# A change to a kernel

A Trainium2 kernel in raw Bass. Each change is traced through the code before it is run; then its result is given, and at the end why.

## The kernel

This version passes the check below. Parts that the changes do not touch are left out, as marked.

~~~python
from contextlib import ExitStack
import concourse.bass as bass
from concourse import mybir
F32 = mybir.dt.float32
F32R = mybir.dt.float32r
BF16 = mybir.dt.bfloat16
ALU = mybir.AluOpType
ACT = mybir.ActivationFunctionType
AX_X = mybir.AxisListType.X
def early_fusion(nc, x, txt, tok_W, tok_b, Win, bin_, Wout, bout, A, Bm, Cm, Dm,
                 gate_w, gate_b, w1, b1, w2, b2, gamma, beta,
                 Wq, bq, Wk, bk, Wv, bv, Wu, bu,
                 U_i, V_i, b_i, U_c, V_c, b_c, U_o, V_o, b_o, out):
    NB, TX, D, NF = x.shape
    TT = txt.shape[1]
    T = TX + TT
    NM = T // 2
    NK = NM // 2
    TOK = T * NB
    L = A.shape[0]
    HD = tok_W.shape[0]
    E, _, F = w1.shape
# ... lines 23 to 26 left out
    CH = 8
    NC = NM // CH
    KC = 4
    NJ = NK // KC
    QM = 4
    NQ = NM // QM
    RB = 32
    NR = T // RB
    GA = 16
    NG = NR * NB // GA
    WBW = T // 2 + T - 1
    assert NB == 64 and D == 64 and F == 128 and T % 4 == 0 and NK % KC == 0
    with ExitStack() as ctx:
        def sb(name, shape, dt=F32):
            return ctx.enter_context(nc.sbuf_tensor(name, shape, dt))
        def sem(name):
            return ctx.enter_context(nc.semaphore(name))
        H = sb("H", [128, NM, D])
        X = sb("X", [128, NM, D])
        UT = sb("UT", [128, NK, 2, D])
        UF = sb("UF", [128, NK, 128])
        Y1 = sb("Y1", [128, NM * D])
        Y2 = sb("Y2", [128, NM * D])
        XC = sb("XC", [128, NM * D])
        BIG = sb("BIG", [128, 32 * D * NF])
# ... lines 52 to 57 stand in the diff
        ii = sb("ii", [128, D], F32R)
        o128 = sb("o128", [128, 128])
        cD = sb("cD", [128, 1])
        mhalf = sb("mhalf", [128, 64])
        wtok = sb("wtok", [128, NF + 1])
        wm = sb("wm", [128, NF + 1])
        bds = sb("bds", [128, L + 2, 128])
        bdt = sb("bdt", [128, L + 2, 128])
        binr = sb("binr", [128, D])
        boutr = sb("boutr", [128, D])
        Am = sb("Am", [D, 2, L, D])
        Am2 = sb("Am2", [D, 2, L, D])
        Cs = sb("Cs", [D, L, D])
        Gk = sb("Gk", [D, L, T])
        BB = sb("BB", [D, L, 2, D])
        WB = sb("WB", [128, L, WBW + 1])
        scr = sb("scr", [128, 1])
        lnab = sb("lnab", [128, L, 2])
        Cx = sb("Cx", [128, T])
        st = sb("st", [128, 4, NM])
# ... lines 78 to 83 left out
        gs = sb("gs", [128, 8, NM])
# ... lines 85 to 87 left out
        bet = sb("bet", [128, D])
# ... lines 89 to 102 left out
        def S(name):
            if name not in sems:
                sems[name] = sem(name)
            return sems[name]
# ... lines 107 to 117 left out
        XF = XD[0:D + 1, :]
        CW = 1024
        bdf = [t[:, :, :].rearrange("p a c -> p (a c)") for t in (bds, bdt)]
        Xcen, Xsqr, Xnrm = [t.rearrange("p (m d) -> p m d", d=D) for t in (bdf[0][:, 0:512], bdf[1][:, 0:512], Y1[:, 2560:3072])]
        XFc = XF.rearrange("p (c k a t) -> p c k a t", c=NC, a=2, t=128)
        AO = XD
        XA = BIG[:, 2048:2048 + TOK]
        XAb = XA.rearrange("p (b t) -> p b t", t=T)
# ... lines 126 to 149 left out
        def ssm_scale(pool, l, j):
# ... lines 151 to 153 left out
            pool.tensor_tensor(st[:, 3, sj], st[:, 2, sj], mhalf[:, 0:KC * 2], ALU.pow).then_inc(S("s_r"), 1)
            pool.wait_ge(S("s_r"), n + 1)
            pool.tensor_tensor(ssm_cols(UT, j).rearrange("p (a d) -> p a d", d=D),
                               XC[:, j * 512:j * 512 + 512].rearrange("p (a d) -> p a d", d=D),
                               st[:, 3, sj].unsqueeze(2).to_broadcast([128, KC * 2, D]), ALU.mult).then_inc(S("s_un"), 1)
        def ssm_cols(t, j):
            return t[:, j * KC:(j + 1) * KC, :, :].rearrange("p k h d -> p (k h d)")
        def ln_dve(dve, p, src, ready, order=range(NC), between=None):
            def front(i, c):
# ... lines 163 to 165 left out
                dve.tensor_reduce(st[:, 0, sc], src[:, sc, :], AX_X, ALU.add).then_inc(S("ln_s"), 1)
                dve.wait_ge(S("ln_s"), n)
                dve.scalar_tensor_tensor(XC[:, c * 512:c * 512 + 512].rearrange("p (a d) -> p a d", d=D),
                                         st[:, 0, sc].unsqueeze(2).to_broadcast([128, CH, D]), -1.0 / D, src[:, sc, :],
                                         ALU.mult, ALU.add).then_inc(S("ln_c"), 1)
            def back(i, c):
# ... lines 172 to 174 left out
                dve.tensor_reduce(st[:, 2, sc], Y2[:, c * 512:c * 512 + 512].rearrange("p (a d) -> p a d", d=D),
                                  AX_X, ALU.add).then_inc(S("ln_v0"), 1)
                dve.wait_ge(S("ln_v0"), n)
                dve.tensor_scalar(st[:, 2, sc], st[:, 2, sc], 1.0 / D, EPS, ALU.mult, ALU.add).then_inc(S("ln_v"), 1)
# ... lines 179 to 185 left out
        def ln_act(act, p, order=range(NC), between=None):
            for i, c in enumerate(order):
                act.wait_ge(S("ln_c"), p * NC + i + 1)
# ... lines 189 to 191 left out
        def ln_pool(pool, p, dst, order=range(NC)):
            for i, c in enumerate(order):
# ... lines 194 to 196 left out
                pool.tensor_tensor(st[:, 3, sc], st[:, 2, sc], mhalf[:, 0:CH], ALU.pow).then_inc(S("ln_r"), 1)
                pool.wait_ge(S("ln_r"), n)
                pool.tensor_tensor(dst(c), XC[:, c * 512:c * 512 + 512].rearrange("p (a d) -> p a d", d=D),
                                   st[:, 3, sc].unsqueeze(2).to_broadcast([128, CH, D]), ALU.mult).then_inc(S("ln_o"), 1)
# ... lines 201 to 208 left out
        nsq = (T - 1).bit_length() - 1
# ... lines 210 to 219 left out
        def xs_pe(pe, lnp, after):
            for c in range(NC):
# ... lines 222 to 224 left out
                for k in range(4):
                    last = pe.transpose(PS[:, 4 + c % 2, k * 128:k * 128 + 128],
                                        X[:, c * CH + 2 * k:c * CH + 2 * k + 2, :].rearrange("p m d -> p (m d)"), ident[:, :])
# ... lines 228 to 249 left out
        GPART = ((0, 2 * CH), (2 * CH, NM))
# ... lines 251 to 263 left out
            JOBS.append(JOBS[-1] + un[3] // 4)
        LAGS = ((1, 2, 2), (2, 3, 4), (2, 3, 4))
        def due(x, us, k):
            return [u for u in us if u + LAGS[UNITS[u][0]][k] == x and (k < 2 or UNITS[u][6])]
        TAIL_DVE = {0: (2, 3), 1: (4, 5), 2: (6, 7), 3: (8, 9, 10), 4: (11, 12), 5: (13, 14)}
        TAIL_POOL = {2: ("pw0", "mu0", "ga"), 4: ("pw1", "mu1")}
        TAIL_ACT = {2: 0, 4: 1}
        EARLY = {46: ((0, 0),), 47: ((0, 1),), 91: ((4, 0),), 92: ((4, 1),), 93: ((5, 0),), 94: ((5, 1),)}
        NPR = NQ * E // 2
        AT = (3 * E - 1, NPR - 1)
        LS0 = 3 * E + 11
        XS = T // 3
        LS1 = NPR + 1
        NSLOT = LS1 + T - XS
        POOLX = NPR
        SB = [E * (j + 1) for j in range(NC)]
        LATER = dict(s0=-5, k0=-4, k1=-4, s1=2, k2=3, k3=3, k4=4, k5=4, sq0=4, k6=5, k7=5, pw0=5, mu0=6, ga=6, k8=8, k9=8, k10=9,
                     sq1=9, k11=10, k12=10, pw1=10, mu1=11, out=13, t0=14, t1=14, k13=14, k14=14)
        def settle_slot(j, p):
# ... lines 283 to 293 stand in the diff
        LAST_C = [LAST_O[-1] + 1, LAST_O[-1] + 2]
        def gate_pair(k):
            return (k + 1) % 2
        def in_unit(i, *parts):
            return [(c, p) for c in XU for p in parts if XU[c][p] == i]
        def settling(g, *parts):
            return [(j, p) for j in range(NC) for p in parts if settle_slot(j, p) == g and (j < NC - 1 or p in ("s0", "k0", "k1"))]
        def residual(g, *parts):
            return [(c, p) for c in range(NC) for p in parts if XB[c] is not None and XB[c] + (XALONE if XB[c] >= NPR else XLATER)[p] == g]
        def step_at(g):
            return g - LS0 if LS0 <= g < LS0 + XS else g - LS1 + XS if g >= LS1 else None
        def units_of(r):
            return [u for u in range(len(UNITS)) if min(UNITS[u][0], 1) == r]
        def begins(g):
            return g == 0 or g - 1 in AT
        def pair_ends(g):
            return g in AT or g == NPR - 1
        def shared(k):
            return 4 * k < XS
        def first_unit(G):
            return [un[1] for un in UNITS].index(G)
# ... lines 315 to 323 left out
        def spread_a(u, k):
            return stat_a(u, k).unsqueeze(3).to_broadcast([128, 2, UNITS[u][3], UNITS[u][4]])
        JR2 = JOBS[[un[0] for un in UNITS].index(2)]
# ... lines 327 to 343 left out
        def _(sp):
            sp.dma_start(wtok[:, 0:NF], tok_W).then_inc(S("ld_tok"), 16)
            sp.dma_start(wtok[:, NF:NF + 1], tok_b.rearrange("(p a) -> p a", a=1)).then_inc(S("ld_tok"), 16)
            xv = x.rearrange("b (m s) i f -> s b m (i f)", s=2)
            for c in XFOLD:
                for s in range(2):
                    sp.dma_start(Xr[64 * s:64 * s + 64, c * CH:(c + 1) * CH, :],
                                 xv[s, :, c * CH:(c + 1) * CH, :]).then_inc(S("ld_x%d" % c), 16)
            tv = txt.rearrange("b (m s) d -> s b m d", s=2)
            for s in range(2):
                sp.dma_start(H[64 * s:64 * s + 64, TX // 2:NM, :], tv[s]).then_inc(S("ld_txt"), 16)
            sp.wait_ge(S("bds0"), 1)
            for s in range(2):
                r = slice(64 * s, 64 * s + 64)
                sp.dma_start(bds[r, 0, r], Win).then_inc(S("ld_bd"), 16)
                sp.dma_start(bds[r, 1:L + 1, r], Dm.rearrange("l o i -> o l i")).then_inc(S("ld_bd"), 16)
                sp.dma_start(bds[r, L + 1, r], Wout).then_inc(S("ld_bd"), 16)
            sp.dma_start(binr[:, :], bin_.rearrange("(a n) -> a n", a=1).to_broadcast([128, D])).then_inc(S("ld_bd"), 16)
            sp.dma_start(boutr[:, :], bout.rearrange("(a n) -> a n", a=1).to_broadcast([128, D])).then_inc(S("ld_bd"), 16)
            for s in range(2):
                sp.dma_start(W1f[64 * s:64 * s + 64, :, :],
                             w1.rearrange("e h f -> h e f")).then_inc(S("ld_w1"), 16)
                sp.dma_start(GWs[64 * s:64 * s + 64, :], gate_w).then_inc(S("ld_w1"), 16)
            sp.dma_start(W10, w1[:, 0, :].rearrange("(a e) f -> a e f", a=1).to_broadcast([128, E, F])).then_inc(S("ld_w1"), 16)
            sp.dma_start(gw0[:, :], gate_w[0:1, :].to_broadcast([128, E])).then_inc(S("ld_w1"), 16)
            sp.dma_start(w2s[:, :, :], w2.rearrange("e f h -> f e h")).then_inc(S("ld_moe"), 16)
            sp.wait_ge(S("b2z"), 1)
            for m in range(CH):
                sp.dma_start(b2d[m:128:CH, m, :], b2).then_inc(S("ld_moe"), 16)
            for k in range(3):
                sp.dma_start(b3[:, k, :], (bq, bk, bv)[k].rearrange("(c p) -> p c", p=128), allow_slow_non_contiguous=True).then_inc(S("ld_at"), 16)
                sp.dma_start(W3s[:, k, :], (Wq, Wk, Wv)[k]).then_inc(S("ld_at"), 16)
            sp.dma_start(bus[0:D, 0:1], bu.rearrange("(p a) -> p a", a=1)).then_inc(S("ld_at"), 16)
            sp.dma_start(Wus[:, :, :], Wu.rearrange("(c p) o -> p c o", p=128)).then_inc(S("ld_at"), 16)
            for g, (u, v, b) in enumerate(((U_i, V_i, b_i), (U_c, V_c, b_c), (U_o, V_o, b_o))):
                sp.dma_start(U3[0:D, g, :], u).then_inc(S("ld_ls"), 16)
                sp.dma_start(U3[D:D + 1, g, :], b.rearrange("(a n) -> a n", a=1)).then_inc(S("ld_ls"), 16)
                for h in range(2):
                    sp.dma_start(V3[64 * h:64 * h + 64, g, :], v).then_inc(S("ld_ls"), 16)
            for t, v, n in ((gbr, gate_b, E), (gam, gamma, D), (bet, beta, D)):
                sp.dma_start(t[:, :], v.rearrange("(a n) -> a n", a=1).to_broadcast([128, n])).then_inc(S("ld_moe"), 16)
            sp.wait_ge(S("w1c"), 2)
            for h in range(2):
                sp.dma_start(W1f[64 * h:64 * h + 1, :, :], b1.rearrange("(a e) f -> a e f", a=1)).then_inc(S("ld_b1"), 16)
# ... lines 388 to 393 stand in the diff
                elif n >= NS:
                    sp.wait_ge(S("m_x"), n - NS + 1)
                q, p = n // (E // 2), n % (E // 2)
                for h in range(2):
                    sp.dma_start(GB[64 * h:64 * h + 64, n % NS, :],
                                 gd[q // 2, 2 * p + h:2 * p + h + 1, q % 2 * 512:q % 2 * 512 + 512].to_broadcast([64, 512])).then_inc(S("gb%d" % (n % NS)), 16)
            for n in range(NQ * E // 2):
                if n == 0:
# ... lines 402 to 407 stand in the diff
                if n == 2 * E:
# ... lines 409 to 418 stand in the diff
            done = {}
            def seq(ins, name):
                done[name] = done.get(name, 0) + 1
                ins.then_inc(S(name), 1)
                pool.wait_ge(S(name), done[name])
            seq(pool.memset(bds[:, :, :], 0.0), "bds0")
            seq(pool.memset(ident[:, :], 0.0), "id0")
            seq(pool.affine_select(out=ident[:, :], in_=ident[:, :], compare_op=ALU.not_equal, fill=1.0,
                               base=0, pattern=[[-1, 128]], channel_multiplier=1), "ident")
            seq(pool.memset(o128[:, :], 1.0 / HD), "cst")
            seq(pool.memset(cD[:, :], 1.0 / D), "cst")
            seq(pool.memset(mhalf[:, :], -0.5), "cst")
            seq(pool.memset(WB[:, :, :], 0.0), "cst")
            seq(pool.memset(lnab[:, :, 0], 1.0 / D), "cst")
            seq(pool.memset(lnab[:, :, 1], EPS), "cst")
            seq(pool.memset(lnab[:, L - 1, 0:1], (1.0 + EPS) / D), "cst")
# ... lines 435 to 440 stand in the diff
                    seq(pool.memset(zo[64 * h:64 * h + 1, k:k + 1], 1.0 * k), "zo")
            seq(pool.memset(mask[:, :], 0.0), "mask")
            seq(pool.memset(valid[:, :], 1.0), "mask")
            for h in range(NP):
                r = slice(RB * h, RB * h + RB)
                seq(pool.affine_select(out=mask[r, :], in_=mask[r, :], compare_op=ALU.is_gt, fill=NEG, base=0,
                                   pattern=[[-1, RB]], channel_multiplier=1), "mask")
                seq(pool.affine_select(out=valid[r, :], in_=valid[r, :], compare_op=ALU.is_gt, fill=0.0, base=0,
                                   pattern=[[0, 1]], channel_multiplier=1), "mask")
            seq(pool.memset(maskT[:, :, :], 0.0), "mask")
            for h in range(128 // RB):
                r = slice(RB * h, RB * h + RB)
                seq(pool.affine_select(out=maskT[r, :, :], in_=maskT[r, :, :], compare_op=ALU.is_gt, fill=NEG, base=0,
                                   pattern=[[0, NP], [1, RB]], channel_multiplier=-1), "mask")
            seq(pool.memset(bus[D:128, :], 0.0), "bus0")
# ... lines 456 to 461 stand in the diff
                seq(pool.tensor_scalar(t, t, f, None, ALU.mult), "wsc")
# ... lines 463 to 478 stand in the diff
                dst = (Ygam, Ynrm)[r]
                if part[0:2] == "sq":
                    pool.wait_ge(S("ln_c"), no)
                    pool.tensor_tensor(Ysqr[:, r, :, :], Ycen[:, r, :, :], Ycen[:, r, :, :], ALU.mult).then_inc(S("ln_q"), 1)
                elif part[0:2] == "pw":
                    pool.wait_ge(S("ln_v"), no)
                    pool.tensor_tensor(st[:, 3, ln_part(r)], st[:, 2, ln_part(r)], mhalf[:, 0:CH], ALU.pow).then_inc(S("ln_r"), 1)
                elif part[0:2] == "mu":
                    pool.wait_ge(S("ln_r"), no)
                    pool.tensor_tensor(dst, Ycen[:, r, :, :], st[:, 3, ln_part(r)].unsqueeze(2).to_broadcast([128, CH, D]),
                                       ALU.mult).then_inc(S("ln_o"), 1)
                else:
                    pool.wait_ge(S("ln_o"), no)
                    pool.tensor_tensor(dst, dst, gam[:, :].unsqueeze(1).to_broadcast([128, CH, D]), ALU.mult).then_inc(S("f_g"), 1)
            def normed(c, part):
                if part == "sq":
                    pool.wait_ge(S("x_c"), c + 1)
                    pool.tensor_tensor(Xsqr, Xcen, Xcen, ALU.mult).then_inc(S("x_q"), 1)
                elif part == "pw":
                    pool.wait_ge(S("x_v"), c + 1)
                    pool.tensor_tensor(st[:, 3, x_part()], st[:, 2, x_part()], mhalf[:, 0:CH], ALU.pow).then_inc(S("x_r"), 1)
                else:
# ... lines 501 to 503 left out
                    pool.tensor_tensor(Xnrm, Xcen, st[:, 3, x_part()].unsqueeze(2).to_broadcast([128, CH, D]), ALU.mult).then_inc(S("x_o"), 1)
# ... lines 505 to 509 left out
            def attend(us):
                for u in span_of(us):
# ... lines 512 to 514 left out
                    if UNITS[us[0]][0]:
                        for part in TAIL_POOL.get(u - us[0], ()):
                            settle(NC - 1, part)
                        for c, part in in_unit(u - us[0], "pw", "mu"):
                            normed(c, part)
            ahead = POOLX
            for g in range(NSLOT):
                if begins(g) and g:
                    pool.wait_ge(S("a_z"), JOBS[units_of(AT.index(g - 1))[-1] + 1])
                if g >= POOLX and g < NPR:
                    end = min(a for a in AT[1:] + (NPR - 1,) if a >= g)
# ... lines 526 to 528 left out
                for c, part in residual(g, "pw", "mu"):
                    if part == "pw" or c not in (4, 5):
# ... lines 531 to 533 left out
                if g in AT:
                    attend(units_of(AT.index(g)))
        @block.scalar
        def _(act):
# ... lines 538 to 547 left out
            for i, c in enumerate(XFOLD):
                act.wait_ge(S("ld_x%d" % c), 32)
                act.activation(H[:, c * CH:(c + 1) * CH, :].rearrange("p m d -> p (m d)"), xcol(c, 0), ACT.Identity,
# ... lines 551 to 559 left out
            with act.Fori(0, L) as l:
# ... lines 561 to 601 left out
            def relu(n, part):
# ... lines 603 to 609 left out
                elif part == 1:
# ... lines 611 to 652 left out
            def squares(j, r):
                act.wait_ge(S("ln_c"), ln_no(j, r))
# ... lines 655 to 676 left out
            def attend(us):
                for x in span_of(us):
# ... lines 679 to 695 left out
                    for c, part in in_unit(x - 1 - us[0], "sq"):
# ... lines 697 to 700 left out
                    for c, part in in_unit(x - us[0], "c0"):
# ... lines 702 to 705 left out
            def tanh_gates(t):
# ... lines 707 to 710 left out
                else:
                    act.activation(Tb[:, t % 2, 0:2 * HN], PS[:, 2 + gate_pair(k), 2 * HN * s:2 * HN * (s + 1)], ACT.Tanh).then_inc(S("l_t"), 1)
                    act.wait_ge(S("l_vo"), t - XS + 1)
# ... lines 714 to 718 left out
            for g in range(NSLOT):
# ... lines 720 to 722 left out
                early = g < NPR and g % (E // 2) == 2 and g >= E // 2 and (g // (E // 2)) * (E // 2) - 1 not in AT
                if early:
                    product_out(g // (E // 2) - 1)
                n = g - 1 if g - 1 < NPR and not begins(g) else None
# ... lines 727 to 736 left out
                for c, part in residual(g, "c0", "sq"):
                    if part == "c0":
# ... lines 739 to 748 left out
                if pair_ends(g) and g < NPR:
# ... lines 750 to 754 left out
                if t in LAST_C:
                    last_out(LAST_C.index(t))
                if g in AT:
                    act.wait_ge(S("gdw"), 16 * NC)
                    (attend0, attend)[AT.index(g)](units_of(AT.index(g)))
        @block.vector
        def _(dve):
# ... lines 762 to 768 left out
            def krylov(i):
                m = 1 << i
                nm = min(m, T - m)
# ... lines 772 to 776 left out
            for i, c in enumerate(XFOLD):
                dve.wait_ge(S("tok0"), i + 1)
                hc = H[:, c * CH:(c + 1) * CH, :].rearrange("p m d -> p (m d)")
                for f in range(1, NF):
                    if f > 1:
                        dve.wait_ge(S("tokf"), (NF - 1) * i + f - 1)
                    dve.scalar_tensor_tensor(hc, xcol(c, f), wm[:, f:f + 1], hc, ALU.mult, ALU.add).then_inc(S("tokf"), 1)
                krylov(i)
            def ready(c):
                if c in XFOLD:
                    dve.wait_ge(S("tokf"), (NF - 1) * (XFOLD.index(c) + 1))
                else:
                    dve.wait_ge(S("ld_txt"), 32)
            ln_dve(dve, 0, H, ready, FOLD, lambda i: krylov(i + len(XFOLD)) if i + len(XFOLD) <= nsq else None)
            dve.wait_ge(S("p_w"), 1)
            dve.wait_ge(S("cst"), 8)
            pw = PS[:, 3, 0:L * T].rearrange("p (l t) -> p l t", l=L)
            dve.tensor_copy(WB[0:64, :, T // 2:T // 2 + T - 1], pw[0:64, :, 0:T - 1]).then_inc(S("p_wb"), 1)
            dve.tensor_copy(WB[64:128, :, T:T + T // 2 - 1], pw[64:128, :, 0:T // 2 - 1]).then_inc(S("p_wb"), 1)
# ... lines 796 to 798 left out
            dve.wait_ge(S("ld_bd"), 16 * 8)
            for j in range(NJ):
                dve.wait_ge(S("w_mm"), j + 1)
                dve.tensor_tensor(ssm_cols(UT, j).rearrange("p (a d) -> p a d", d=D),
                                  PS[:, j % 3, :].rearrange("p (a d) -> p a d", d=D),
                                  binr[:, :].unsqueeze(1).to_broadcast([128, KC * 2, D]), ALU.add).then_inc(S("w_u"), 1)
            with dve.Fori(0, L) as l:
                dve.wait_ge(S("s_cps"), l + 1)
                dve.tensor_copy(Cx[:, :], PS[:, 6, 0:T]).then_inc(S("s_cc"), 1)
                def back(j):
# ... lines 809 to 811 left out
                    dve.tensor_reduce(st[:, 2, sj], Y2[:, j * 512:j * 512 + 512].rearrange("p (a d) -> p a d", d=D),
                                      AX_X, ALU.add).then_inc(S("s_v0"), 1)
                    dve.wait_ge(S("s_v0"), n)
                    dve.tensor_scalar(st[:, 2, sj], st[:, 2, sj], lnab[:, bass.ds(l, 1), 0], lnab[:, bass.ds(l, 1), 1],
                                      ALU.mult, ALU.add).then_inc(S("s_v"), 1)
                for j in range(NJ):
# ... lines 818 to 826 left out
                    dve.tensor_reduce(st[:, 0, sj], y3, AX_X, ALU.add).then_inc(S("s_s"), 1)
                    dve.wait_ge(S("s_s"), n)
                    dve.scalar_tensor_tensor(XC[:, j * 512:j * 512 + 512].rearrange("p (a d) -> p a d", d=D),
                                             st[:, 0, sj].unsqueeze(2).to_broadcast([128, KC * 2, D]), -1.0 / D, y3,
                                             ALU.mult, ALU.add).then_inc(S("s_c"), 1)
                back(NJ - 1)
            dve.wait_ge(S("hb"), 1)
            for j in range(NJ):
                dve.wait_ge(S("o_mm"), j + 1)
                hv = view_km(H)[:, j * KC:(j + 1) * KC, :, :]
                dve.tensor_tensor(hv, PS[:, j % 3, :].rearrange("p (k h d) -> p k h d", h=2, d=D), hv, ALU.add).then_inc(S("o_h"), 1)
            ln_dve(dve, 1, H, lambda c: dve.wait_ge(S("o_h"), 2 * (c % (NC // 2)) + 2))
            def gate(p, k):
                a, b = GPART[p]
                n = b - a
                def tile(i):
                    return Y1[:, NM * E * i:NM * E * (i + 1)].rearrange("p (m e) -> p m e", e=E)[:, a:b, :]
                def stat(i):
                    return gs[:, i, a:b]
                def spread(i):
                    return stat(i).unsqueeze(2).to_broadcast([128, n, E])
                LG, SC, K1, K2 = tile(0), tile(1), tile(2), tile(3)
                revb = rev[:, :].unsqueeze(1).to_broadcast([128, n, E])
# ... lines 850 to 852 left out
                elif k == GEXP:
# ... lines 854 to 856 left out
                if k == 0:
                    op = dve.tensor_tensor(LG.rearrange("p (q r) e -> p q r e", r=2), lps,
                                           gbr[:, :].unsqueeze(1).unsqueeze(1).to_broadcast([128, n // 2, 2, E]), ALU.add)
                elif k in (1, 7):
                    op = dve.tensor_reduce(stat(k // 7), LG, AX_X, ALU.max)
                elif k in (2, 8):
                    op = dve.tensor_tensor(SC, LG, spread(k // 8), ALU.is_equal)
                elif k in (3, 9):
                    op = dve.tensor_tensor(SC, SC, revb, ALU.mult)
                elif k in (4, 10):
                    op = dve.tensor_reduce(stat(2), SC, AX_X, ALU.max)
                elif k in (5, 11):
                    op = dve.tensor_tensor(K1 if k == 5 else K2, revb, spread(2), ALU.is_equal)
                elif k == 6:
                    op = dve.scalar_tensor_tensor(LG, K1, -3e38, LG, ALU.mult, ALU.add)
                elif k == 12:
                    op = dve.tensor_tensor(stat(3), stat(1), stat(0), ALU.subtract)
                elif k == 13:
                    op = dve.tensor_scalar(stat(5), stat(4), 1.0, None, ALU.add)
                elif k == 14:
                    op = dve.reciprocal(stat(6), stat(5))
                elif k == 15:
                    op = dve.tensor_tensor(stat(7), stat(4), stat(6), ALU.mult)
                elif k < 18:
# ... lines 881 to 887 left out
            def weights():
# ... lines 889 to 896 left out
                for k in range(2):
                    t = slice(0, 2) if k == 0 else slice(2, 3)
                    n = (2 - k) * NP
                    dve.tensor_tensor(W3T[:, t, :, :].rearrange("p a c d -> p (a c) d"), PS[:, 6 + k, 0:n * D].rearrange("p (c d) -> p c d", d=D),
                                      s3[:, 2 * NP * k:2 * NP * k + n].unsqueeze(2).to_broadcast([128, n, D]), ALU.add).then_inc(S("W3T"), 1)
# ... lines 902 to 906 left out
                    dve.wait_ge(S("rev"), E)
                if c >= 2:
                    for k in range((0, 6, 13, 17)[c - 2], (6, 13, 17, GOPS)[c - 2]):
                        gate(0, k)
            xs_dve(dve, first_gates)
            gate(1, 0)
            def settle(j, k):
                def step(*ks):
                    return k in ks
                if step(0, 1, 2, 3):
                    q, odd = k // 2, k % 2
                    ps = PS[:, 7, :].rearrange("p (m a d) -> p m a d", a=2, d=D)[:, :, odd, :]
                    y = Ysum[:, q * QM:(q + 1) * QM, :]
                    if odd:
                        dve.wait_ge(S("mo_y"), 4 * j + k)
                        dve.tensor_tensor(y, ps, y, ALU.add).then_inc(S("mo_y"), 1)
                    else:
                        dve.wait_ge(S("mo_tp"), 2 * j + q + 1)
# ... lines 925 to 930 stand in the diff
                r = 0 if k < 8 else 1
                src = H[:, bass.ds(j * CH, CH), :] if r else Ysum
                if step(4, 9):
                    if not r:
                        dve.wait_ge(S("mo_y"), 4 * j + 4)
                    dve.tensor_reduce(st[:, 0, ln_part(r)], src, AX_X, ALU.add).then_inc(S("ln_s"), 1)
                if step(5, 10):
                    dve.wait_ge(S("ln_s"), ln_no(j, r))
                    dve.scalar_tensor_tensor(Ycen[:, r, :, :], st[:, 0, ln_part(r)].unsqueeze(2).to_broadcast([128, CH, D]), -1.0 / D,
                                             src, ALU.mult, ALU.add).then_inc(S("ln_c"), 1)
                if step(6, 11):
                    dve.wait_ge(S("ln_q"), ln_no(j, r))
                    dve.tensor_reduce(st[:, 2, ln_part(r)], Ysqr[:, r, :, :], AX_X, ALU.add).then_inc(S("ln_v0"), 1)
                if step(7, 12):
                    dve.wait_ge(S("ln_v0"), ln_no(j, r))
                    dve.tensor_scalar(st[:, 2, ln_part(r)], st[:, 2, ln_part(r)], 1.0 / D, EPS, ALU.mult, ALU.add).then_inc(S("ln_v"), 1)
                if step(13, 14):
                    a = k - 13
# ... lines 949 to 952 left out
            def weigh(n):
# ... lines 954 to 957 left out
                dve.tensor_tensor(Rb[:, n % 4, :], XD[:, q * 512:(q + 1) * 512], GB[:, n % NS, :], ALU.mult).then_inc(S("m_x"), 1)
            def bias_in(c):
                dve.wait_ge(S("b2x"), c + 1)
                xc = X[:, c * CH:(c + 1) * CH, :]
# ... lines 962 to 983 left out
            def masked(u):
# ... lines 985 to 987 left out
                dve.tensor_tensor(Pb[u % 3].rearrange("p a (q c) -> p (a q) c", q=4), PS[:, 0:2, :].rearrange("p a (q c) -> p (a q) c", q=4),
                                  maskT[:, :, :].rearrange("p h i -> p (h i)").unsqueeze(1).to_broadcast([128, 8, 128]), ALU.add).then_inc(S("st_ev"), 1)
# ... lines 990 to 1012 left out
                    if x - 2 in us:
                        z_out(x - 2, 0)
                    if x in us:
                        less_max(x)
                    if x - 2 in us:
                        z_out(x - 2, 2)
                    if x - 1 in us:
                        keys_out(x - 1)
                    if x in us and x:
                        total(x)
            def attend(us):
                for x in span_of(us):
                    if x - 1 in us:
                        total(x - 1)
                    if x in us:
                        less_max(x)
                    for u in due(x, us, 0):
                        keys_out(u)
                    for u in due(x, us, 1):
# ... lines 1032 to 1038 stand in the diff
                ps = PS[:, x_bank(c), :].rearrange("p (m a d) -> p m a d", a=2, d=D)
                hc = H[:, q * QM:(q + 1) * QM, :]
                if a == 0:
                    dve.wait_ge(S("ao_tp"), q + 1)
                else:
                    dve.wait_ge(S("a_h"), 2 * q + 1)
                dve.tensor_tensor(hc, ps[:, :, a, :], hc, ALU.add).then_inc(S("a_h"), 1)
            def norm(c, k):
                h = H[:, c * CH:(c + 1) * CH, :]
                if k == 0:
                    dve.wait_ge(S("a_h"), 4 * c + 4)
                    dve.tensor_reduce(st[:, 0, x_part()], h, AX_X, ALU.add).then_inc(S("x_s"), 1)
                if k == 1:
                    dve.wait_ge(S("x_s"), c + 1)
                    if c:
                        dve.wait_ge(S("x_o"), c)
                    dve.scalar_tensor_tensor(Xcen, st[:, 0, x_part()].unsqueeze(2).to_broadcast([128, CH, D]), -1.0 / D, h,
                                             ALU.mult, ALU.add).then_inc(S("x_c"), 1)
                if k == 2:
                    dve.wait_ge(S("x_q"), c + 1)
                    dve.tensor_reduce(st[:, 2, x_part()], Xsqr, AX_X, ALU.add).then_inc(S("x_v0"), 1)
                if k == 4:
                    dve.wait_ge(S("x_r"), c + 1)
                    dve.wait_ge(S("x_tp"), c)
                    dve.tensor_tensor(Xnrm, Xcen, st[:, 3, x_part()].unsqueeze(2).to_broadcast([128, CH, D]), ALU.mult).then_inc(S("x_o"), 1)
                if k == 3:
                    dve.wait_ge(S("x_v0"), c + 1)
                    dve.tensor_scalar(st[:, 2, x_part()], st[:, 2, x_part()], 1.0 / D, EPS, ALU.mult, ALU.add).then_inc(S("x_v"), 1)
# ... lines 1067 to 1073 left out
                dve.wait_ge(S("l_a"), t + 1)
                if t == 0:
                    dve.tensor_scalar(Cb[:, 1, :], Cb[:, 0, :], 0.5, None, ALU.mult).then_inc(S("l_c"), 1)
                else:
                    dve.wait_ge(S("l_hc"), t)
                    dve.scalar_tensor_tensor(Cb[:, 1, :], Cb[:, 0, :], 0.5, HC, ALU.mult, ALU.add).then_inc(S("l_c"), 1)
            def hidden(t):
                tb = Tb[:, t % 2, :]
                if t % 4 == 0 and t:
                    dve.wait_ge(S("l_tp"), t // 4)
                dve.wait_ge(S("l_tc"), t + 1)
                dve.scalar_tensor_tensor(HB[:, t % 4, :], tb[:, 2 * HN:G3], 1.0, TC, ALU.add, ALU.mult).then_inc(S("l_h"), 1)
                dve.wait_ge(S("l_h"), t + 1)
                dve.scalar_tensor_tensor(HC, HB[:, t % 4, :], 0.5, Cb[:, 1, :], ALU.mult, ALU.mult).then_inc(S("l_hc"), 1)
            def output(k):
                dve.wait_ge(S("l_tp"), k + 1)
                m = slice(2 * k, 2 * k + 2)
                dve.scalar_tensor_tensor(X[:, m, :], PS[:, 4 + k % 2, 0:2 * D].rearrange("p (m d) -> p m d", d=D), 0.5,
                                         H[:, m, :], ALU.mult, ALU.add).then_inc(S("l_out"), 1)
# ... lines 1093 to 1101 stand in the diff
                    copy_x(c)
            FIRST = ((1, 2), (3, 4), (5, 6), (7, 8), (9, 10), (11, 12), (), (13, 14, 15), (16, 17), (18,))
            dve.wait_ge(S("mask"), 3 + 2 * NP + 128 // RB)
            ahead = 0
            for g in range(NSLOT):
                t = step_at(g)
                if begins(g) and g:
                    dve.wait_ge(S("a_z"), JOBS[units_of(AT.index(g - 1))[-1] + 1])
                if begins(g) and g < NPR:
                    if g == 0:
                        weigh(0)
                        weigh(1)
                    ahead = g + 2
                if t is not None:
                    cell(t)
                if ahead <= g + 2 < NPR and not (g in AT or g + 1 in AT):
                    weigh(g + 2)
                if t is not None:
                    hidden(t)
                    if t % 4 == 1 and t > 4 and not begins(g - 1):
                        output(t // 4 - 1)
                if g == 0:
                    bias_in(0)
                    bias_in(1)
                if g < len(FIRST):
                    for k in FIRST[g]:
                        gate(1, k)
# ... lines 1129 to 1137 stand in the diff
                        continue
                    residual_part(c, part)
                for j, part in settling(g, *["k%d" % k for k in range(15)]):
                    settle(j, int(part[1:]))
                if g in AT:
                    if t is not None:
                        output(t // 4)
                    dve.wait_ge(S("gdw"), 16 * NC)
                    (attend0, attend)[AT.index(g)](units_of(AT.index(g)))
            output(T // 4 - 1)
        @block.tensor
        def _(pe):
            pe.wait_ge(S("cst"), 1)
            pe.wait_ge(S("ld_tok"), 32)
            pe.matmul(PS[:, 0, 0:NF + 1], o128[:, :], wtok[:, :], start=True, stop=True).then_inc(S("p_wmps"), 1)
            pe.wait_ge(S("ident"), 1)
            pe.wait_ge(S("ld_a"), 64)
            for l in range(L):
# ... lines 1156 to 1161 left out
            for i in range(nsq + 1):
                m = 1 << i
                nm = min(m, T - m)
# ... lines 1165 to 1178 left out
            for l in range(L):
                last = pe.matmul(PS[:, 3, l * T:l * T + T], BB[:, l, :, :].rearrange("p a b -> p (a b)"), Gk[:, l, :], start=True, stop=True)
            last.then_inc(S("p_w"), 1)
            pe.wait_ge(S("ld_bd"), 16 * 8)
# ... lines 1183 to 1186 left out
            xk = halves(X)
# ... lines 1188 to 1201 left out
            def toeplitz(l, j):
                pe.wait_ge(S("s_uf"), l * NJ + j + 1)
                for tt in range(2 * KC * j, 2 * KC * (j + 1)):
                    o = T // 2 - 1 - tt
                    r = slice(64 * (tt % 2), 64 * (tt % 2) + 64)
                    mm = pe.matmul(PS[r, 6, 0:T], UF[:, tt // 2, r],
                                   WB[:, l, o:o + T], start=(tt < 2), stop=(tt >= T // 2 - 2))
# ... lines 1209 to 1216 left out
            def spread(j):
                c = Cx[:, :].rearrange("p (h k s) -> p s k h", h=2, s=2)
                for s in range(2):
                    r = slice(64 * s, 64 * s + 64)
                    mm = pe.matmul(PS[r, j % 3, :].rearrange("p (k h d) -> p k h d", h=2, d=D), ii[:, :].bitcast(F32),
                                   c[:, s, j * KC:(j + 1) * KC, :].unsqueeze(3).to_broadcast([128, KC, 2, D]), start=False, stop=True)
# ... lines 1223 to 1350 left out
                if x_bank(c) == 0:
                    return pe.matmul(dst, src, ident[:, :], start=True, stop=True)
                return pe.transpose(dst, src, ident[:, :])
            def att_out(c, h):
                q = 2 * c + h
                pe.wait_ge(S("o_ev"), 4 * (c // 2) + 4 + (c // 2 == NR - 1))
                borrow(("a_h", 2 * q + 2))
                for k in range(QM):
                    m = q * QM + k
                    mm = turn_block(c, k, AO[:, m * 128:(m + 1) * 128])
                mm.then_inc(S("ao_tp"), 1)
            def turn_x(c):
                pe.wait_ge(S("x_o"), c + 1)
                borrow(("x_f", c + 1), ("x_g", c + 1))
                for k in range(4):
                    mm = turn_block(c, k, Xnrm[:, 2 * k:2 * k + 2, :].rearrange("p m d -> p (m d)"))
                mm.then_inc(S("x_tp"), 1)
            def gates_x(k, gs):
# ... lines 1369 to 1375 stand in the diff
                        pe.wait_ge(S("l_t"), 4 * (k - 1))
                        pe.wait_ge(S("l_out"), k - 1)
                        if not shared(k - 2):
                            pe.wait_ge(S("l_to"), 4 * (k - 1) - XS)
                xt = XF[:, 4 * NB * k:4 * NB * (k + 1)].rearrange("p (s h b) -> p s h b", h=2, b=HN)
                for g in gs:
                    if shared(k):
                        dst = PS[:, 4 + k % 2, 0:4 * G3].rearrange("p (s g b) -> p s g b", g=3, b=HN)[:, :, g, :]
                    elif g < 2:
                        dst = PS[:, 2 + gate_pair(k), 0:8 * HN].rearrange("p (s g b) -> p s g b", g=2, b=HN)[:, :, g, :]
                    else:
                        dst = PS[:, 6 + gate_pair(k), 0:4 * HN].rearrange("p (s b) -> p s b", b=HN)
                    first = g == 0 or (g == 2 and not shared(k))
                    for h in range(2):
                        mm = pe.matmul(dst[64 * h:64 * h + 64], U3[:, g, :], xt[:, :, h, :], start=first, stop=(k == 0), skip_group_check=True)
                if k == 0 and 2 in gs:
                    mm.then_inc(S("l_vg"), 1)
            def gates_h(t):
                s, k = t % 4, t // 4
                pe.wait_ge(S("l_h"), t)
                for g in range(3):
# ... lines 1397 to 1405 left out
                    elif g == 2:
# ... lines 1407 to 1426 left out
            def up(n):
                p = n % (E // 2)
                if n < POOLX:
                    pe.wait_ge(S("m_x"), n + 1)
# ... lines 1431 to 1452 left out
            def score(u):
# ... lines 1454 to 1471 left out
                for a in range(2):
                    mm = pe.matmul(scores(UNITS[u])[:, a, :, RB * r:RB * r + RB], identb[:, :],
                                   mask[:, :].unsqueeze(1).to_broadcast([128, n, RB]), start=False, stop=True)
# ... lines 1475 to 1504 left out
            def gather(u, k0):
# ... lines 1506 to 1509 left out
                for k in ks:
                    q = JOBS[u] + k
                    n0, n1 = z_done(q if q >= JR2 else max(0, q - 1))
                    if q >= JR2 or q % 2 == 0:
                        pe.wait_ge(S("z_ev0"), n0)
                    if q == JR2 or q < JR2 and q % 2:
                        pe.wait_ge(S("z_ev1"), n1)
# ... lines 1517 to 1575 left out
            def attend(us):
                nU, nO, nX = 2 * UNITS[us[0]][1] + 4, UNITS[us[0]][1], us[0]
                for x in span_of(us):
# ... lines 1579 to 1606 left out
                    for c, part in in_unit(x - us[0], "ao0", "ao1", "turn"):
                        pe.wait_ge(S("u_ev0"), nU)
                        pe.wait_ge(S("xt_ev"), nX)
                        if part == "turn":
# ... lines 1611 to 1617 left out
            for g in range(NSLOT):
                t = step_at(g)
                if begins(g) and g:
                    U = units_of(AT.index(g - 1))[-1] + 1
# ... lines 1622 to 1626 left out
                if t:
                    gates_h(t)
                    if t == XS:
# ... lines 1630 to 1633 left out
                    if t in LAST_O:
                        last_project(LAST_O.index(t))
                if g < NPR and g not in (AT[0] + 1, AT[0] + 2):
# ... lines 1637 to 1641 left out
                if 2 <= g < NPR and not begins(g) and not begins(g - 1):
                    down(g - 2)
                if t is not None and t % 4 >= 2 and 4 * (t // 4 + 1) < T and step_at(g + 4 - t % 4) is not None:
# ... lines 1645 to 1654 left out
                for c, part in residual(g, "ao0", "ao1", "turn"):
                    if part == "turn":
# ... lines 1657 to 1664 left out
                if g >= LS1 and t < T - 1 and t not in LAST_O and not residual(g, "ao0", "ao1", "turn"):
                    n = (256, 448, 176, 272)[t % 4] + (160 if residual(g, "n0", "n1", "n2", "mu") else 0)
                    b = 0 if t <= LAST_C[-1] + 1 else 1
                    pe.matmul(PS[:, b, 0:n], W1f[:, 0, :], w2s[:, 0:8, :].rearrange("p e d -> p (e d)")[:, 0:n], start=True, stop=True)
                for G, half in EARLY.get(g, ()):
                    if G == 4 and half == 0:
                        pe.wait_ge(S("l_t"), XS)
                        pe.wait_ge(S("l_out"), XS // 4 - 1)
# ... lines 1673 to 1681 left out
                elif g == AT[1]:
# ... lines 1683 to 1686 left out
                if g in AT:
# ... lines 1688 to 1691 left out
                    (attend0, attend)[AT.index(g)](units_of(AT.index(g)))
            out_tp(T // 4 - 1)
# ... lines 1694 to 1717 left out
~~~

## The check

Each version is built for the chip and then run in the instruction-level simulator with its race detector on. The run must end, and the outputs must be finite and agree with the reference within bounds. A version can fail by a data race, a semaphore race, a deadlock, NaN or inf, wrong values, a read of memory that it has not written, or a refusal by the build. The simulator fills memory that was never written with NaN and refuses most reads of bytes that still belong to an earlier tile. The race detector takes semaphore waits and drains, with what follows from them, as order. Queue order serves between TensorE's matmuls and transposes, except in the row-tile case below; on another engine it does not order a compute instruction's write after an earlier compute instruction's read, whatever the distance. It also counts as data races, when nothing orders them, two engines on one PSUM bank and 32-partition quadrant, reads included; two matmuls from different row tiles of one tiling mode into one bank and quadrant; and two Pool instructions in which different Q7 cores both read or both write the same 16 partitions, the cores being counted from each operand's start partition. A wait on an engine's compute instruction covers its earlier compute instructions. Most reads of SBUF or PSUM bytes last written under another tensor's name are refused, padding included.

## Change 1, to the kernel above

~~~diff
--- before.py
+++ after.py
@@ -52,6 +52,7 @@
         XD = sb("XD", [128, TOK])
         EX = sb("EX", [128, 4096])
         LS = sb("LS", [128, 448])
+        one = sb("one", [D + 1, 128])
         P2 = sb("P2", [128, 1024])
         ident = sb("ident", [128, 128])
         identb = sb("identb", [128, 128], BF16)
@@ -283,11 +284,11 @@
             if j in (1, 4) and p in ("out", "t0", "t1", "k13", "k14"):
                 return SB[j] + LATER[p] - 1
             return SB[j] + LATER[p] + (7 if j == 2 and p not in ("s0", "k0", "k1") else 0)
-        XB = (3 * E + 2, 3 * E + 13, None, None, NPR + 14, NPR + 34)
-        XALONE = dict(ao0=0, r0=0, q0=1, ao1=4, r1=4, q1=5, n0=6, n1=7, sq=8, n2=9, n3=9, pw=9, ones=10, mu=11, turn=12, c0=12, c1=12)
-        XLATER = dict(ao0=0, ao1=1, r0=0, q0=0, r1=1, q1=1, n0=2, n1=2, ones=3, sq=3, n2=4, n3=4, pw=4, mu=5, turn=7, c0=7, c1=7)
-        XU = {2: dict(ao0=11, r0=11, q0=11, ao1=12, r1=12, q1=12, n0=13, n1=14, sq=14, n2=15, n3=15, pw=15, mu=15, ones=17, turn=19, c0=19, c1=19),
-              3: dict(ao0=16, r0=16, q0=16, ao1=20, r1=20, q1=20, n0=20, n1=21, sq=21, n2=22, n3=22, pw=22, mu=22, ones=23, turn=24, c0=24, c1=24)}
+        XB = (3 * E + 2, 3 * E + 13, None, None, NPR + 14, NPR + 30)
+        XALONE = dict(ao0=0, r0=0, q0=1, ao1=4, r1=4, q1=5, n0=6, n1=7, sq=8, n2=9, n3=9, pw=9, mu=11, turn=12, c0=12, c1=12)
+        XLATER = dict(ao0=0, ao1=1, r0=0, q0=0, r1=1, q1=1, n0=2, n1=2, sq=3, n2=4, n3=4, pw=4, mu=5, turn=7, c0=7, c1=7)
+        XU = {2: dict(ao0=11, r0=11, q0=11, ao1=12, r1=12, q1=12, n0=13, n1=14, sq=14, n2=15, n3=15, pw=15, mu=15, turn=19, c0=19, c1=19),
+              3: dict(ao0=16, r0=16, q0=16, ao1=20, r1=20, q1=20, n0=20, n1=21, sq=21, n2=22, n3=22, pw=22, mu=22, turn=24, c0=24, c1=24)}
         def x_bank(c):
             return 0 if XB[c] is not None and XB[c] >= NPR else 7
         LAST_O = [XS + 1 + 2 * c for c in range(NP)]
@@ -388,6 +389,13 @@
             def gates_write(c):
                 sp.wait_ge(S("g_t"), c + 1)
                 sp.dma_start(gd[c, :, :].rearrange("e t -> (e t)").rearrange("(p t) -> p t", p=128), GT[:, c, :]).then_inc(S("gdw"), 16)
+            def ones(c):
+                sp.wait_ge(S("one"), 1)
+                sp.wait_ge(S("ao_tp"), 2 * c + 2)
+                sp.dma_start(XF[D:D + 1, c * CW:(c + 1) * CW].rearrange("p (a c) -> p a c", c=128),
+                             one[D:D + 1, :].unsqueeze(1).to_broadcast([1, CW // 128, 128])).then_inc(S("ones%d" % c), 16)
+            ONES = [XB[c] + XLATER["ao1"] + 6 for c in range(2)]
+            LAST_ONES = {XS // 4 - 1: (2, 3), (XB[4] + 8 - LS1 + XS) // 4: (4,), (XB[5] + 8 - LS1 + XS) // 4: (5,)}
             def gates_spread(n):
                 if n >= NS + POOLX:
                     sp.wait_ge(S("m_xp"), n - NS - POOLX + 1)
@@ -402,6 +410,8 @@
                     gates_write(0)
                     gates_write(1)
                     sp.wait_ge(S("gdw"), 32)
+                if n in ONES:
+                    ones(ONES.index(n))
                 if n == 22:
                     for c in range(2, NC):
                         gates_write(c)
@@ -409,10 +419,13 @@
                     sp.wait_ge(S("gdw"), 16 * NC)
                 gates_spread(n)
             ov = out.rearrange("b (m s) d -> s b m d", s=2)
-            with sp.Fori(0, T // 4) as i:
+            for i in range(T // 4):
+                if i in LAST_ONES:
+                    for c in LAST_ONES[i]:
+                        ones(c)
                 sp.wait_ge(S("l_out"), i + 1)
                 for h in range(2):
-                    sp.dma_start(ov[h, :, bass.ds(2 * i, 2), :], X[64 * h:64 * h + 64, bass.ds(2 * i, 2), :]).then_inc(S("st"), 16)
+                    sp.dma_start(ov[h, :, 2 * i:2 * i + 2, :], X[64 * h:64 * h + 64, 2 * i:2 * i + 2, :]).then_inc(S("st"), 16)
             sp.wait_ge(S("st"), 16 * 2 * (T // 4))
         @block.gpsimd
         def _(pool):
@@ -435,6 +448,7 @@
             seq(pool.memset(lnab[:, L - 1, 1:2], EPS * EPS), "cst")
             seq(pool.tensor_copy(identb[:, :], ident[:, :]), "identb")
             seq(pool.memset(b2d, 0.0), "b2z")
+            seq(pool.memset(one[D:D + 1, :], 1.0), "one")
             for k in range(2):
                 seq(pool.memset(zo[:, k:k + 1], 1.0 - k), "zo")
                 for h in range(2):
@@ -456,6 +470,9 @@
             for e in range(E):
                 seq(pool.memset(rev[:, e:e + 1], float(E - e)), "rev")
             ln_pool(pool, 0, lambda c: halves(X)[:, c % (NC // 2) * CH:(c % (NC // 2) + 1) * CH, c // (NC // 2), :], order=FOLD)
+            pool.wait_ge(S("ln_c"), NC)
+            pool.wait_ge(S("ld_bd"), 16 * 8)
+            pool.tensor_tensor(H[:, :, :], H[:, :, :], boutr[:, :].unsqueeze(1).to_broadcast([128, NM, D]), ALU.add).then_inc(S("hb"), 1)
             pool.wait_ge(S("ld_at"), 16 * 8)
             pool.wait_ge(S("ld_ls"), 16 * 12)
             for t, f in ((b3[:, :, :], 1.0 / D), (U3[:, 0:3:2, :], 0.5), (V3[:, 0:3:2, :], 0.25), (V3[:, 1, :], 0.5)):
@@ -463,16 +480,16 @@
             pool.wait_ge(S("ld_w1"), 16 * 6)
             seq(pool.tensor_tensor(W1f[:, :, :], W1f[:, :, :], W10, ALU.subtract), "w1c")
             seq(pool.tensor_tensor(GWs[:, :], GWs[:, :], gw0[:, :], ALU.subtract), "w1c")
-            pool.wait_ge(S("ln_c"), NC)
-            pool.wait_ge(S("ld_bd"), 16 * 8)
-            pool.tensor_tensor(H[:, :, :], H[:, :, :], boutr[:, :].unsqueeze(1).to_broadcast([128, NM, D]), ALU.add).then_inc(S("hb"), 1)
             with pool.Fori(0, L) as l:
                 for j in range(NJ):
                     ssm_scale(pool, l, j)
             ln_pool(pool, 1, lambda c: X[:, c * CH:(c + 1) * CH, :])
             pool.wait_ge(S("ln_c"), 2 * NC)
             pool.wait_ge(S("ld_moe"), 16 * 12)
-            pool.tensor_tensor(H[:, :, :], H[:, :, :], bet[:, :].unsqueeze(1).to_broadcast([128, NM, D]), ALU.add).then_inc(S("hb"), 1)
+            for c in range(NC):
+                pool.wait_ge(S("m_x"), E + c)
+                hc = H[:, c * CH:(c + 1) * CH, :]
+                pool.tensor_tensor(hc, hc, bet[:, :].unsqueeze(1).to_broadcast([128, CH, D]), ALU.add).then_inc(S("hb"), 1)
             def settle(j, part):
                 r = int(part[-1]) if part != "ga" else 0
                 no = ln_no(j, r)
@@ -925,6 +942,7 @@
                         dve.tensor_tensor(y, ps, X[:, bass.ds(j * CH + q * QM, QM), :], ALU.add).then_inc(S("mo_y"), 1)
                 if step(8):
                     dve.wait_ge(S("f_g"), j + 1)
+                    dve.wait_ge(S("hb"), j + 2)
                     h = H[:, bass.ds(j * CH, CH), :]
                     dve.tensor_tensor(h, h, Ygam, ALU.add).then_inc(S("f_h"), 1)
                     dve.wait_ge(S("f_h"), j + 1)
@@ -1032,7 +1050,7 @@
                         z_out(u, 0)
                     for k in TAIL_DVE.get(x - 1 - us[0], ()):
                         settle(NC - 1, k)
-                    for c, part in in_unit(x - 1 - us[0], "r0", "q0", "r1", "q1", "n0", "n1", "ones", "n2", "n3", "c1"):
+                    for c, part in in_unit(x - 1 - us[0], "r0", "q0", "r1", "q1", "n0", "n1", "n2", "n3", "c1"):
                         residual_part(c, part)
             def att_residual(c, h, a):
                 q = 2 * c + h
@@ -1093,9 +1111,6 @@
             def residual_part(c, part):
                 if part[0] in "rq":
                     att_residual(c, int(part[1]), "rq".index(part[0]))
-                elif part == "ones":
-                    dve.wait_ge(S("ao_tp"), 2 * c + 2)
-                    dve.memset(XF[D:D + 1, c * CW:(c + 1) * CW], 1.0).then_inc(S("ones"), 1)
                 elif part[0] == "n":
                     norm(c, int(part[1]))
                 else:
@@ -1129,9 +1144,8 @@
                 if 12 <= g < 16:
                     bias_in(g - 10)
                 if g == 15:
-                    dve.wait_ge(S("hb"), 2)
                     dve.wait_ge(S("b2a"), NC)
-                for c, part in residual(g, "r0", "q0", "r1", "q1", "n0", "n1", "ones", "n2", "n3", "mu", "c1"):
+                for c, part in residual(g, "r0", "q0", "r1", "q1", "n0", "n1", "n2", "n3", "mu", "c1"):
                     if part == "mu":
                         if c in (4, 5):
                             norm(c, 4)
@@ -1369,7 +1383,7 @@
                 if 0 in gs:
                     pe.wait_ge(S("x_f"), k // 4 + 1)
                     pe.wait_ge(S("x_g"), k // 4 + 1)
-                    pe.wait_ge(S("ones"), k // 4 + 1)
+                    pe.wait_ge(S("ones%d" % (k // 4)), 16)
                     if 4 * k == XS + 4:
                         pe.wait_ge(S("o_ev"), NG - 1)
                     if k >= 2:
~~~

### Trace

1. The hunks in order.
 - `one`, [65,128] F32, is a new SBUF tensor.
 - `XB[5]` goes from NPR+34 to NPR+30, and "ones" leaves the three slot tables.
 - SP gains `ones(c)`, `ONES`, `LAST_ONES`, and semaphores `ones0..5`.
 - `ones` is called inside the spread loop and inside the now unrolled output loop.
 - Pool sets `one`.
 - The first `hb` add on H moves ahead of the weight scaling. The second is cut into NC chunks, each behind `m_x`.
 - `settle` step 8 waits `hb` >= j+2, and the wait at g == 15 goes.
 - The DVE memset of row D of XF goes, and PE waits `ones%d`.

2. Sizes. XB has six entries over the chunks, so NC = 6, NM = 48, T = 96, NQ = 12, TOK = 6144. XA ends at BIG column 8192, which matches 32·64·4. With E = 16, NPR = 96 and AT = (47, 95), which fits the EARLY keys 46, 47 and 91 to 94. Then LS0 = 59, XS = 32, LS1 = 97, NSLOT = 161, and XB = (50, 61, None, None, 110, 126). `ONES` = [50+1+6, 61+1+6] = [57, 68]. `LAST_ONES` = {7: (2,3), 53//4 = 13: (4,), 69//4 = 17: (5,)}. The keys are distinct and lie below T//4 = 24, so each c is called exactly once.

3. `one`: who writes it? `seq(pool.memset(one[D:D + 1, :], 1.0), "one")` fills partition 64, columns 0..127. The DMA reads exactly that row after `sp.wait_ge(S("one"), 1)`. Source shape after the broadcast is [1,8,128], and the destination [1,1024] is split as (8,128). Both are F32 in SBUF. The Trainium skill's DMA page allows a source to repeat; the destination names each element once. Growth is 512 bytes per partition.

4. Does the DMA write race with users of row 64 of XD? Columns are c·1024 to c·1024+1023. `att_out(c,h)` reads AO at m·128, m = (2c+h)·4+k, the same 1024 columns, and increments `ao_tp` once per h. SP waits `ao_tp` >= 2c+2, so both reads are over. PE had waited `o_ev` before them, so the AO writes are covered through PE. For c = 0 the `weigh` reads of these columns are n < 16, long before the AO writes that PE waited for. The X copies land in the D feature rows below row D, since row D was the ones part's own. Closed by the `ao_tp` wait.

5. Does PE read early, or can another chunk's increment meet its wait? PE waits `ones%d` >= 16 for k//4, one semaphore for one DMA. The DMA page states that only the full 16 means all data has landed, and that two DMAs in flight on one semaphore may mislead; separate semaphores avoid that. Later k of the same chunk find the value still at 16.

6. Can SP block a broadcast that someone needs first? At n = 57 SP has issued spreads 0..56, then waits `ao_tp` >= 2. PE gives that in slot 51 (XB 50, ao1 = 1). `weigh(57)` runs in DVE slot 55; up to slot 51 DVE needs n <= 53, already issued. Its `a_h` partner in slot 50 is DVE's own residual. The turn is slot 57 and cell 0 slot 59. SP's earlier waits are on `m_x` values already passed. At n = 68: `ao_tp` >= 4 comes in slot 62, needing n <= 64, and t = 16 is slot 75. No cycle.

7. The output loop. Before i = 7 SP waits `l_out` >= 7: output(6) is at t = 29, slot 88, before the second attention. SP then waits `ao_tp` >= 6 and 8, both produced in that attention (ao1 at unit steps 12 and 20), while nothing there needs SP's stores. Chunk 2 is first used for k = 8, in slot 96, ahead of t = 32. Had `ones(2)` been placed at i = 8, it would wait output(7) at slot 98; it is at i = 7, so that cycle is absent.

8. i = 13: `l_out` >= 13 is passed by output(12), t = 53, slot 118. `ao_tp` >= 10 comes in slot 110+4 = 114. k = 16 belongs to t = 64, with its early gates from t = 62, slot 127. i = 17: `l_out` >= 17 is output(16), t = 69, slot 134; `ao_tp` >= 12 is slot 130; k = 20 starts at t = 78, slot 143. Both closed. Unrolling leaves 48 stores and the final wait of 16·48 unchanged.

9. XB[5] = 126: its parts take slots 126..138, after chunk 4's 110..122. LAST_C ends at most near t = 41, slot 106, if NP is 4 (its definition is left out; PSUM width gives at most 4). The shift is four slots, so t % 4 phases are kept. Bank 0 is used by the turns, while the filler matmul is in bank 1 for those t. `turn` at 138 precedes slot 143.

10. First `hb` add moved. It waits `ln_c` >= 6, so DVE's centring reads of all H are done, and `ld_bd` >= 128 for `boutr`. SP issues those loads after `bds0` only, ahead of its `w1c` wait, so the later `w1c` makes no loop. DVE still waits `hb` >= 1 before `o_h`.

11. Second add in chunks. Pool waits `m_x` >= 16, 17, ..., 21, that is weigh(15)..weigh(20); the last runs in DVE slot 18. Does DVE need Pool before then? `settle(0, 4)` is slot 16+4 = 20, and the Pool-made value (`ln_r`) comes after it. The removed `hb` >= 2 wait at slot 15 would have been satisfiable too, but no longer stands in the way. GB spreads up to n = 20 come before the n == 22 write block. No deadlock.

12. Does every DVE touch of H follow its chunk? Chunk j finishes at `hb` = j+2: j = 0 gives 2, j = 5 gives 7, equal to the total 1+6. Step 8 waits exactly j+2, in slot 24 for j = 0. Steps 9 and 10 follow it. `att_residual` touches chunk 0 in slot 50 and chunk 1 in slot 61, after their settles (slots 24 and 40); chunk 5 settles in the first tail steps while its residual is at 126. Steps before 8 use Ysum and X, not H. Pool's LN reads of H are covered by `ln_c` >= 12 issued on DVE, and `bet` by `ld_moe`.

13. Removed memset: its `ao_tp` >= 2c+2 wait is also taken by `att_residual` for q = 2c+1, so `norm` loses no order.

14. Forecast. The riskiest new access is the SP write into row 64 of XD; `sp.wait_ge(S("ao_tp"), 2 * c + 2)` closes its front and `ones%d` its back. The slot arithmetic on SP shows no cycle. What remains is only in left-out lines, such as the `borrow` body and PE's gate schedule. The change is expected to run and give the same values.

Verdict before the run: it passes the check (chance of passing: 83 in 100).

### Result

The version passed the check. It also gave the right result on a Trainium2 chip.

## Why change 1 passed

A near version failed with a semaphore race:

~~~text
SemaphoreRace: PE (I-8663) waits for semaphore $126 ones >= 48, which can be met by SP (I-440) (incremented it to 48) and also by SP (I-443) (incremented it to 64): on hardware the wait may pass after either.
~~~

From that version to this one:

~~~diff
--- before.py
+++ after.py
@@ -394,5 +394,5 @@
                 sp.wait_ge(S("ao_tp"), 2 * c + 2)
                 sp.dma_start(XF[D:D + 1, c * CW:(c + 1) * CW].rearrange("p (a c) -> p a c", c=128),
-                             one[D:D + 1, :].unsqueeze(1).to_broadcast([1, CW // 128, 128])).then_inc(S("ones"), 16)
+                             one[D:D + 1, :].unsqueeze(1).to_broadcast([1, CW // 128, 128])).then_inc(S("ones%d" % c), 16)
             ONES = [XB[c] + XLATER["ao1"] + 6 for c in range(2)]
             LAST_ONES = {XS // 4 - 1: (2, 3), (XB[4] + 8 - LS1 + XS) // 4: (4,), (XB[5] + 8 - LS1 + XS) // 4: (5,)}
@@ -1384,5 +1384,5 @@
                     pe.wait_ge(S("x_f"), k // 4 + 1)
                     pe.wait_ge(S("x_g"), k // 4 + 1)
-                    pe.wait_ge(S("ones"), 16 * (k // 4 + 1))
+                    pe.wait_ge(S("ones%d" % (k // 4)), 16)
                     if 4 * k == XS + 4:
                         pe.wait_ge(S("o_ev"), NG - 1)
~~~

The easiest place to break is the hand-over of row D of `XF` from SP to PE. Six DMAs now replace an in-order DVE memset, and two are issued together: `LAST_ONES` maps 7 to `(2, 3)`. Only `sp.wait_ge(S("one"), 1)` and `sp.wait_ge(S("ao_tp"), 2 * c + 2)` stand between them, and they order nothing about when the first DMA completes.

The near version counted all six on one semaphore, with PE waiting `16 * (k // 4 + 1)`. For k//4 = 2 that is `ones >= 48`. The message names SP I-440, which raised the count to 48, and I-443, which raised it to 64. At 16 per DMA these are the third and fourth calls, `ones(2)` and `ones(3)`. Partial completions of chunk 3's DMA can fill the count while chunk 2's row has not fully landed.

Here `.then_inc(S("ones%d" % c), 16)` and `pe.wait_ge(S("ones%d" % (k // 4)), 16)` leave each wait a single DMA that can meet it. The deciding rule comes from the message and agrees with the Trainium skill's DMA page: transfers in flight together need a semaphore each unless the wait counts them all, and only the full 16 of each means that its data landed.

The front edge holds because both PE reads of the chunk's `AO` columns precede `ao_tp` = 2c+2. The SP order closes no cycle: `ones(2)` comes after the wait for `l_out` >= 7, which is met in slot 88, before the second attention.

The trace in hindsight. The forecast was right. Step 5 decided it: it asked whether another chunk's increment could meet PE's wait, and named the fault that the near version showed. One sentence of step 12 is wrong: the printed operations of `ln_pool` read XC and `st`, not H. It is DVE's `ln_dve` that reads H, and `ln_c` >= 12 covers those reads, so the order that the step claims still holds. Steps 6 to 8 recount correctly: `ONES` is [57, 68], the `LAST_ONES` keys are 7, 13 and 17, and slots 118 and 134 precede 127 and 143 respectively. Step 2 inferred E and NF, whose values are not printed; step 4 inferred the rows of the X copies, step 7 the first use of chunk 2, and step 9 the value of NP, whose lines are left out. The pass settles the doubt in step 14 about `borrow` and PE's gate schedule for the simulator run, and the chip gave the right result.

To carry over. When an engine's in-order writes become several DMAs, look for two that can be in flight together, and check that each consumer waits for the full 16 of every DMA it counts, on a semaphore that any other DMA raises only in order after that wait or after the increments it counted. Then check that the issuing queue's earlier waits do not depend on that consumer.
